# A change to a kernel

A Trainium2 kernel in raw Bass. Each change is traced through the code before it is run; then its result is given, and at the end why.

## The inputs

The reference program's inputs, by name, type and shape:

~~~text
x: float32 [6250, 256]
src: int32 [106250]
dst: int32 [106250]
edge_weight: float32 [106250]
L0_gnn_weight: float32 [256, 256]
L0_gnn_hop_logits: float32 [2]
L1_gnn_eps: float32 []
L1_gnn_W1: float32 [256, 512]
L1_gnn_b1: float32 [512]
L1_gnn_g1: float32 [512]
L1_gnn_beta1: float32 [512]
L1_gnn_W2: float32 [512, 1024]
L1_gnn_b2: float32 [1024]
L1_gnn_g2: float32 [1024]
L1_gnn_beta2: float32 [1024]
L1_gnn_W3: float32 [1024, 512]
L1_gnn_b3: float32 [512]
L1_gnn_g3: float32 [512]
L1_gnn_beta3: float32 [512]
L1_gnn_W4: float32 [512, 256]
L1_gnn_b4: float32 [256]
~~~

## The kernel

This version passes the check below. Parts that the changes do not touch are left out, as marked.

~~~python
from contextlib import ExitStack
import concourse.bass as bass
from concourse import mybir
F32 = mybir.dt.float32
F32R = mybir.dt.float32r
I32 = mybir.dt.int32
ALU = mybir.AluOpType
ACT = mybir.ActivationFunctionType
AX_X = mybir.AxisListType.X
P = 128
N = 6250
D = 256
E = 106250
DH = D // P
LN_EPS = 1e-5
BN_EPS = 1e-5
GT = 8
GROUPS = -(-E // (GT * P))
TILES = GROUPS * GT
RING = 4
WIN = P
CT = 4
CN = CT * P
FULL = N // CN
CHUNKS = FULL + 1
TAIL = N - FULL * CN
NT = FULL * CT + 1
ROWS = NT * P
QT = 4
QUADS = TILES // QT
COPIES = QT
ZR = -(-(N + P) // (QUADS // 4))
SPARE = ZR * (QUADS // 4)
FAR = 65536.0
H1, H2, H3 = 512, 1024, 512
K1, K2, K3, K4 = D // P, H1 // P, H2 // P, H3 // P
assert TAIL <= P and FULL % 2 == 0 and GROUPS % RING == 0 and GT == 2 * QT and SPARE >= ROWS
assert SPARE % (CHUNKS * ZR) == 0 and ZR <= P
def over_chunks(eng, step):
    for q in range(2):
        step(0, q, CT, True)
    with eng.Fori(1, FULL // 2) as i:
        for q in range(2):
            step(i, q, CT, False)
    step(FULL // 2, 0, 1, False)
def over_groups(eng, step):
    for q in range(RING):
        step(0, q, True, False)
    with eng.Fori(1, GROUPS // RING - 1) as i:
        for q in range(RING):
            step(i, q, False, False)
    for q in range(RING):
        step(GROUPS // RING - 1, q, False, True)
def over_quads(eng, step):
    for q in range(4):
        step(0, q, True, False)
    with eng.Fori(1, QUADS // 4 - 1) as i:
        for q in range(4):
# ... lines 59 to 64 stand in the diff
        def sb(name, shape, dt=F32):
            return ctx.enter_context(nc.sbuf_tensor(name, shape, dt))
        def both(name, n):
            with nc.sbuf_tensor(name, [P, n], F32) as a:
                pass
            return a, sb(name + "_r", [P, n], F32R)
        def sem(name):
            return ctx.enter_context(nc.semaphore(name))
        def dram(name, shape):
            return nc.dram_tensor(name, shape, F32, kind="Internal").ap()
        table = [dram("table_hop1", (ROWS, D)), dram("table_hop2", (ROWS, D)), dram("table_gin", (ROWS, D))]
        copies = [[dram(f"hop{h + 1}_copy{k}", (SPARE, D)) for k in range(COPIES)] for h in range(2)]
        x1_dram = dram("x1_dram", (ROWS, D))
        z2_dram = dram("z2_dram", (CHUNKS * P, K3 * CN))
        big = sb("big", [P, K2 * N])
        sum_b, sum_r = both("sum_b", DH * ROWS)
        edge_buf, edge_r = both("edge_buf", 5 * TILES)
        work, work_r = both("work", 8 * CT * D)
        w1_all, w1_r = both("w1", K1 * H1)
        w1_sb = w1_all[:, :].rearrange("p (k m) -> p k m", k=K1)
        w4_sb = sb("w4_sb", [P, K4, D])
        iota = sb("iota", [P, WIN])
        ident = sb("ident", [P, P])
        ones = sb("ones", [P, P])
        acc_b = sum_b[:, :].rearrange("p (h n) -> p h n", h=DH)
        z = big[:, :].rearrange("p (m n) -> p m n", m=K2)
        src_all = edge_buf[:, 0:TILES]
        dst_all = edge_buf[:, TILES:2 * TILES]
        dst_loc = edge_buf[:, 2 * TILES:3 * TILES]
        w_all = edge_buf[:, 3 * TILES:4 * TILES]
        to_all = edge_buf[:, 4 * TILES:5 * TILES].bitcast(I32)
        rows = work[:, 0:2 * GT * D].rearrange("p (s t d) -> p s t d", s=2, t=GT)
        onehot = work[:, 2 * GT * D:2 * GT * (D + WIN)].rearrange("p (s t w) -> p s t w", s=2, t=GT)
        dst_i = work[:, 0:TILES].bitcast(I32)
# ... lines 99 to 107 stand in the diff
            return big[:, at[0] - 2 * n:at[0]]
        window = place(D).rearrange("p (s d) -> p s d", s=2)
        same = place(QT * P).rearrange("p (s t e) -> p s t e", s=2, t=QT)
        hot = place(QT * P).rearrange("p (s t e) -> p s t e", s=2, t=QT)
        mix = place(QT * P).rearrange("p (s t e) -> p s t e", s=2, t=QT)
        msgs = place(QT * D).rearrange("p (s t d) -> p s t d", s=2, t=QT)
        hr, nr = [place(CT * D).rearrange("p (s t d) -> p s t d", s=2, t=CT) for _ in range(2)]
        wg_sb = place(DH * D // 2).rearrange("p (k m) -> p k m", k=DH)
        zeros = place(D // 2)
        at[0] += NT * D
        x_res = big[:, at[0] - NT * D:at[0]]
        before = big[:, at[0]:at[0] + P]
        same_src = big[:, at[0] + P:at[0] + (1 + QT) * P].rearrange("p (t e) -> p t e", e=P)
        assert at[0] + (1 + QT) * P <= K2 * N
        base_bc = sb("base_bc", [P, GROUPS])
        reach = sb("reach", [P, 2])
        base_i = sb("base_i", [1, GROUPS], I32)
# ... lines 125 to 134 left out
        hw = sb("hw", [P, 8])
# ... lines 136 to 147 left out
        b4_bc = sb("b4_bc", [P, D])
        stats = edge_buf[:, 4 * CN:4 * CN + K3 * CHUNKS * 6].rearrange("p (m c s) -> p m c s", m=K3, c=CHUNKS)
        at = [4 * CN + K3 * CHUNKS * 6]
# ... lines 151 to 153 left out
        assert at[0] + 10 * K3 + K1 * H1 <= 5 * TILES and 3 * K3 * CN <= DH * ROWS
# ... lines 155 to 159 left out
        w2_raw, w3_raw = [work[:, K2 * H2:2 * K2 * H2].rearrange("p (k m) -> p k m", k=kk) for kk in (K2, K3)]
# ... lines 161 to 167 left out
        x1_in = sum_b[:, 2 * K4 * CN:2 * K4 * CN + 2 * CT * D].rearrange("p (s t d) -> p s t d", s=2, t=CT)
        o_out = sum_b[:, 2 * K4 * CN + 2 * CT * D:2 * K4 * CN + 4 * CT * D].rearrange("p (s t d) -> p s t d", s=2, t=CT)
        ps = ctx.enter_context(nc.psum_tensor("ps", [P, 8, 512], F32))
        ps_rows = [ps[:, 2 * s:2 * s + 2, :].rearrange("p b (t d) -> p (b t) d", d=D) for s in range(2)]
# ... lines 172 to 174 left out
        ps_msg = [ps[:, 4 + 2 * s:6 + 2 * s, :].rearrange("p b (t d) -> p (b t) d", d=D) for s in range(2)]
# ... lines 176 to 178 left out
        consts_made = sem("consts_made")
# ... lines 180 to 183 left out
        edges_ready = sem("edges_ready")
# ... lines 185 to 188 left out
        zeros2_stored = sem("zeros2_stored")
        hop_done = sem("hop_done")
        window_in = [sem("window_in0"), sem("window_in1")]
# ... lines 192 to 202 left out
        scattered = [sem(f"scattered{k}") for k in range(COPIES)]
# ... lines 204 to 236 left out
        sup_mm = sem("sup_mm")
        sup_rows = sem("sup_rows")
        sup_stored = [sem(f"sup_stored{q}") for q in range(2)]
        t2_in = [sem(f"t2_in{q}") for q in range(2)]
        t2_half = sem("t2_half")
        t2_other = sem("t2_other")
        t2_rows = sem("t2_rows")
        t2_stored = [sem(f"t2_stored{q}") for q in range(2)]
# ... lines 245 to 250 stand in the diff
        c_other = sem("c_other")
        c_sum = sem("c_sum")
        c_x1 = sem("c_x1")
        c_turned = sem("c_turned")
        c_cols = sem("c_cols")
        z_mm = [sem(f"z{n}_mm") for n in range(3)]
        z_evac = [sem(f"z{n}_evac") for n in range(3)]
        z_stat = [sem(f"z{n}_stat") for n in range(3)]
# ... lines 259 to 283 left out
        def rows_of(t, c, tiles):
            return t[bass.ds(c * CN, tiles * P), :].rearrange("(t p) d -> p t d", p=P)
        def x_rows(c, tiles):
            return x_res[:, bass.ds(c * CT * D, tiles * D)]
        def x_tile(c, t):
            return x_res[:, bass.ds(c * CT * D + t * D, D)]
        def base_of(c, tiles):
            return acc_b[:, :, bass.ds(c * CN, tiles * P)]
        def as_base(buf, tiles):
            return buf[:, 0:tiles, :].rearrange("p t d -> p (t d)").rearrange("p (h n) -> p h n", h=DH)
        def zero_rows(eng, h, i, s):
            for k in range(COPIES):
                eng.dma_start(copies[h][k][bass.ds(i * ZR, ZR), :], zeros[0:ZR, :]).then_inc(s, 16)
        def is_near(eng):
            eng.wait_ge(edges_ready, 1)
            return eng.value_load(reach_i[0:1, 0:1], min_val=0, max_val=N) < WIN
        @block.sync
        def _(sp):
            sp.dma_start(dst_i, dst_t).then_inc(edges_in, 16)
            sp.dma_start(dst_gi[0:GROUPS, :], dst_g).then_inc(edges_in, 16)
# ... lines 304 to 313 left out
            def ln0(i, q, tiles, first):
# ... lines 315 to 317 left out
                if tiles == CT:
                    to = x_rows(c, tiles).rearrange("p (t d) -> p t d", d=D)
                    sp.dma_start(to, rows_of(x, c, tiles)).then_inc(ln_in[0][q], 16)
                else:
                    sp.wait_ge(ln_pad, 1)
                    sp.dma_start(x_rows(c, 1)[0:TAIL, :], x[FULL * CN:N, :]).then_inc(ln_in[0][q], 16)
                if first and q == 0:
                    sp.wait_ge(zeroed, 1)
                n = SPARE // CHUNKS
                for k in range(COPIES):
                    sp.dma_start(copies[0][k][bass.ds(c * n, n), :].rearrange("(p a) d -> p a d", p=ZR),
# ... lines 329 to 334 stand in the diff
                    sp.wait_ge(s, n)
                def load(i, q, first, last):
                    if q % 2 == 0:
                        g = 2 * i + q // 2
                        par = q // 2
                        base = sp.value_load(base_i[0:1, bass.ds(g, 1)], min_val=0, max_val=ROWS - WIN)
                        if not first:
                            sp.wait_ge(msg_mm, off + 4 * i + q - 2)
# ... lines 343 to 356 stand in the diff
                    sp.dma_start(parts[:, q, k, 0:tiles, :], rows_of(copies[h][k], 2 * i + q, tiles)).then_inc(s[q], 16)
            hop(0, [(sup_stored[0], 16 * (FULL // 2 + 1)), (sup_stored[1], 16 * (FULL // 2))])
            def t2(i, q, tiles, first):
# ... lines 360 to 367 stand in the diff
                load_parts(1, i, q, tiles, ln_in[1])
            over_chunks(sp, mid_in)
            sp.wait_ge(c_x1, CHUNKS)
            sp.dma_start(x1_dram.rearrange("(t p) d -> p t d", p=P),
                         x_res.rearrange("p (t d) -> p t d", d=D)).then_inc(x1_stored, 16)
            sp.wait_ge(hop_done, 3)
            sp.dma_start(w2_raw, W2.rearrange("(k p) m -> p k m", p=P)).then_inc(w2_in, 16)
            def z2_save(i, q, tiles, first):
                n = CN if tiles == CT else TAIL
# ... lines 377 to 381 left out
            over_chunks(sp, z2_save)
            sp.wait_ge(z_mm[1], K3 * CHUNKS)
            sp.dma_start(w3_raw, W3.rearrange("(k p) m -> p k m", p=P)).then_inc(w3_in, 16)
            for h in range(2):
                sp.wait_ge(z2_stored[h], 16 * CHUNKS)
# ... lines 387 to 392 left out
            over_chunks(sp, z2_load)
            sp.wait_ge(z_mm[2], K4 * CHUNKS)
            sp.wait_ge(x1_stored, 16)
            def last(i, q, tiles, first):
                if not first:
                    sp.wait_ge(o_ready, 2 * i + q - 1)
                sp.dma_start(x1_in[:, q, 0:tiles, :], rows_of(x1_dram, 2 * i + q, tiles)).then_inc(x1_loaded[q], 16)
            over_chunks(sp, last)
            sp.wait_ge(o_stored[0], 16 * (FULL // 2 + 1))
            sp.wait_ge(o_stored[1], 16 * (FULL // 2))
        @block.gpsimd
        def _(pool):
            pool.memset(ident[:, :], 0.0).then_inc(consts_made, 1)
            pool.wait_ge(consts_made, 1)
            pool.affine_select(out=ident[:, :], in_=ident[:, :], compare_op=ALU.not_equal, fill=1.0, base=0,
# ... lines 408 to 413 stand in the diff
                               pattern=[[-1, P]], channel_multiplier=1).then_inc(consts_made, 1)
            pool.iota(spare_row[:, :], pattern=[[0, 1]], base=N, channel_multiplier=1,
                      allow_small_or_imprecise_dtypes=True).then_inc(consts_made, 1)
            pool.wait_ge(dst_cast, 1)
            t0 = TILES - GT
            pool.affine_select(out=dst_all[:, t0:TILES], in_=dst_all[:, t0:TILES], compare_op=ALU.is_ge, fill=FAR,
                               base=E - 1 - t0 * P, pattern=[[-P, GT]], channel_multiplier=-1).then_inc(dst_masked, 1)
            def support(i, q, tiles, first):
                c = 2 * i + q
                pool.wait_ge(ln_h[0], c + 1)
                pool.tensor_copy(base_of(c, tiles), as_base(hr[:, q], tiles)).then_inc(h_kept, 1)
                pool.wait_ge(sup_rows, c + 1)
                pool.sem_inc(scatter_opened, 1)
                pool.dma_start(rows_of(table[0], c, tiles), nr[:, q, 0:tiles, :]).then_inc(sup_stored[q], 16)
            over_chunks(pool, support)
            near = is_near(pool)
            def far_hop(h, sums):
                with pool.Fori(0, TILES) as t:
                    n = h * TILES + t
                    pool.wait_ge(far_src, n + 1)
                    pool.sem_inc(scatter_opened, 1)
                    pool.indirect_dma_start(rows[:, 0, 0, :], None, table[h],
# ... lines 436 to 438 left out
                    pool.indirect_dma_start(sums, bass.IndirectOffsetOnAxis(to_ring[:, 0, 0:1], 0),
                                            msgs[:, 0, 0, :], None, compute_op=ALU.add).then_inc(far_done, 16)
            def scatter_hop(h, sums_ready):
                off = h * QUADS
                for s, n in sums_ready:
                    pool.wait_ge(s, n)
                def scatter(i, q, first, last):
                    u = 4 * i + q
                    pool.wait_ge(msg_done, off + u + 1)
                    pool.wait_ge(to_staged, off + u + 1)
                    pool.sem_inc(scatter_opened, 1)
                    for t in range(QT):
                        if not (first and q == 0):
                            pool.wait_ge(scattered[t], 16 * (off + u))
                            pool.sem_inc(scatter_opened, 1)
                        pool.indirect_dma_start(copies[h][t], bass.IndirectOffsetOnAxis(to_ring[:, q, t:t + 1], 0),
                                                msgs[:, q % 2, t, :], None, compute_op=ALU.add).then_inc(scattered[t], 16)
# ... lines 456 to 461 stand in the diff
                pool.wait_ge(loaded[q], 16 * COPIES * (i + 1))
                pool.tensor_tensor(parts[:, q, 2, 0:tiles, :], parts[:, q, 2, 0:tiles, :], parts[:, q, 3, 0:tiles, :],
                                   ALU.add).then_inc(done_, 1)
            def add_base(i, q, tiles, first):
                c = 2 * i + q
                add_parts(i, q, tiles, ln_in[1], c_quarter)
                pool.wait_ge(c_quarter, c + 1)
                to = as_base(parts[:, q, 2], tiles)
# ... lines 470 to 478 stand in the diff
                for s, n in table_ready:
                    pool.wait_ge(s, n)
                def gather(i, q, first, last):
                    par = q % 2
                    pool.wait_ge(idx_ready, off + RING * i + q + 1)
                    if not (first and q < 2):
                        pool.wait_ge(mm_done, off + RING * i + q - 1)
                    pool.sem_inc(gather_opened, 1)
                    for t in range(GT):
                        pool.indirect_dma_start(rows[:, par, t, :], None, table[2],
# ... lines 489 to 491 left out
                with pool.Else():
                    with pool.Fori(0, QUADS // 4) as i:
                        pool.dma_start(copies[0][0][bass.ds(i * ZR, ZR), :], zeros[0:ZR, :]).then_inc(far_zeroed, 16)
                    pool.wait_ge(far_zeroed, 16 * (QUADS // 4))
                    far_hop(2, copies[0][0])
                    pool.wait_ge(far_done, 16 * 3 * TILES)
                    with pool.Fori(0, NT) as b:
                        pool.dma_start(rows[:, 0, 1, :], copies[0][0][bass.ds(b * P, P), :]).then_inc(far_back, 16)
# ... lines 500 to 503 left out
            for loaded, raw, (hi, lo), kk in ((None, w1_sb, w1_split, K1), (w2_in, w2_raw, w2_split, K2),
# ... lines 505 to 509 left out
                for k in range(kk):
# ... lines 511 to 513 left out
                    pool.tensor_tensor(lo[:, k, :], raw[:, k, :], hi[:, k, :].bitcast(F32), ALU.subtract).then_inc(w_split, 1)
        @block.scalar
        def _(act):
            act.wait_ge(prep, 2)
            act.activation(hw[:, 0:2], lg[:, :], ACT.Exp, bias=hw[:, 3:4]).then_inc(act_small, 1)
# ... lines 519 to 527 left out
            def ln0(i, q, tiles, first):
# ... lines 529 to 532 left out
                ln_std_and_norm(0, i, q, tiles, hr)
# ... lines 534 to 537 left out
            over_chunks(act, ln0)
            near = is_near(act)
            def first_hop(h):
                off = h * QUADS
                def stage_src(i, q, first):
# ... lines 543 to 545 left out
                    act.wait_ge(edges_ready, 1)
# ... lines 547 to 562 left out
                def stage_to(i, q, first):
# ... lines 564 to 566 left out
                    if not first:
                        for t in range(QT):
                            act.wait_ge(scattered[t], 16 * (off + u - 3))
                    act.wait_ge(edges_ready, 1)
                    act.copy(to_ring[:, q, :], to_all[:, bass.ds(u * QT, QT)]).then_inc(to_staged, 1)
                def step(i, q, first, last):
                    take_mix(i, q, first)
                    if not (first and q == 0):
                        take_msgs(i if q > 0 else i - 1, (q - 1) % 4, first)
# ... lines 576 to 595 stand in the diff
                if not first:
                    act.wait_ge(ln_stored[q], 16 * i)
                    act.wait_ge(c_turned, c - 1)
                ln_std_and_norm(1, i, q, tiles, nr)
                act.wait_ge(ln_h[1], c + 1)
                act.dma_start(rows_of(table[2], c, tiles), nr[:, q, 0:tiles, :]).then_inc(ln_stored[q], 16)
                act.wait_ge(c_turned, c + 1)
                act.activation(acc_b[:, :, bass.ds(c * CN, tiles * P)], ps_cols[q][:, :, 0:tiles * P], ACT.Copy,
                               scale=eps_sb[:, 1:2]).then_inc(c_cols, 1)
            over_chunks(act, mid)
            def fill(i, q, first, last):
# ... lines 607 to 609 left out
                act.wait_ge(edges_ready, 1)
# ... lines 611 to 613 left out
            with act.Else():
                act.wait_ge(edges_ready, 1)
# ... lines 616 to 625 left out
            over_chunks(act, z1)
# ... lines 627 to 666 left out
            with act.Fori(1, FULL // 2 - 1) as i:
# ... lines 668 to 690 left out
            with act.Fori(1, FULL // 2) as i:
# ... lines 692 to 704 left out
            def store(i, q, tiles):
                c = 2 * i + q
                act.wait_ge(o_ready, c + 1)
                if tiles == CT:
                    act.dma_start(rows_of(out, c, tiles), o_out[:, q, :, :]).then_inc(o_stored[q], 16)
# ... lines 710 to 714 left out
            with act.Fori(1, FULL // 2) as i:
# ... lines 716 to 723 left out
        def _(dve):
            small = [0]
            def chain(ins):
                small[0] += 1
                ins.then_inc(dve_small, 1)
                dve.wait_ge(dve_small, small[0])
            dve.memset(zeros, 0.0).then_inc(zeroed, 1)
            dve.memset(x_tile(FULL, 0)[96:P, :], 0.0).then_inc(ln_pad, 1)
            dve.wait_ge(edges_in, 64)
            dve.tensor_copy(dst_all, dst_i).then_inc(dst_cast, 1)
            chain(dve.tensor_copy(src_all, src_i))
            dve.wait_ge(vectors_in, 16 * 12)
            dve.tensor_tensor(hw[:, 2:3], lg[:, 0:1], lg[:, 1:2], ALU.max).then_inc(prep, 1)
            dve.wait_ge(prep, 1)
            dve.tensor_scalar(hw[:, 3:4], hw[:, 2:3], -1.0, None, ALU.mult).then_inc(prep, 1)
# ... lines 739 to 745 stand in the diff
            dve.wait_ge(prep_mm, 1)
# ... lines 747 to 752 stand in the diff
            by_group = [a.rearrange("p (g t) -> p g t", t=GT) for a in (dst_loc, dst_all)]
            chain(dve.tensor_tensor(by_group[0], by_group[1], base_bc[:, :].unsqueeze(2).to_broadcast([P, GROUPS, GT]),
                                    ALU.subtract))
            dve.wait_ge(act_small, 1)
            chain(dve.tensor_tensor(hw[:, 4:5], hw[:, 0:1], hw[:, 1:2], ALU.add))
            chain(dve.reciprocal(hw[:, 5:6], hw[:, 4:5]))
            chain(dve.tensor_scalar(hw[:, 6:8], hw[:, 0:2], hw[:, 5:6], None, ALU.mult))
            dve.memset(done[:, :], 0.0).then_inc(edges_ready, 1)
            near = is_near(dve)
            def ln_coefficients(n, i, q, tiles):
# ... lines 763 to 773 left out
                dve.tensor_scalar(lve[:, q, 0:tiles], lmv[:, q, 0:tiles, 1], LN_EPS, None, ALU.add).then_inc(ln_var[n], 1)
# ... lines 775 to 777 left out
                dve.scalar_tensor_tensor(out=lnm[:, q, 0:tiles], in0=lmv[:, q, 0:tiles, 0], scalar=-1.0,
                                         in1=lrs[:, q, 0:tiles], op0=ALU.mult, op1=ALU.mult).then_inc(ln_coef[n], 1)
# ... lines 780 to 795 left out
            over_chunks(dve, ln0_step)
            support(FULL // 2, 0, 1)
            def far_hop(h):
                with dve.Fori(0, TILES) as t:
                    n = h * TILES + t
# ... lines 801 to 806 left out
                    else:
                        added, read, weight = dst_all, src_all, ones[:, 0:1]
                        dve.tensor_scalar(src_ring[:, 0, 0:1], added[:, col], float(N), None, ALU.min).then_inc(far_step, 1)
                    dve.tensor_scalar(from_any[:, :], read[:, col], float(N - 1), None, ALU.min).then_inc(far_src, 1)
                    dve.wait_ge(far_turned, n + 1)
                    dve.wait_ge(far_step, 4 * n + 1)
                    dve.tensor_scalar(same[:, 0, 0, :], ps_src[0][:, 0, :], src_ring[:, 0, 0:1], weight,
                                      ALU.is_equal, ALU.mult).then_inc(far_same, 1)
                    dve.scalar_tensor_tensor(out=same_src[:, 0, :], in0=ps_src[0][:, 0, :], scalar=src_ring[:, 0, 0:1],
                                             in1=before, op0=ALU.is_equal, op1=ALU.mult,
# ... lines 817 to 819 left out
                    dve.tensor_scalar(to, src_ring[:, 0, 0:1], -1.0, spare_row[:, 0:1], ALU.mult, ALU.add).then_inc(far_step, 1)
                    dve.wait_ge(far_step, 4 * n + 3)
                    dve.scalar_tensor_tensor(out=to, in0=dup[:, 0, 0:1], scalar=1.0, in1=to,
                                             op0=ALU.min, op1=ALU.mult).then_inc(far_step, 1)
                    dve.wait_ge(far_step, 4 * n + 4)
                    dve.tensor_tensor(to_ring[:, 0, 0:1], src_ring[:, 0, 0:1], to, ALU.add)
# ... lines 826 to 828 left out
            def first_hop(h):
                off = h * QUADS
                def step(i, q, first, last):
                    u = 4 * i + q
                    par = q % 2
                    cols = bass.ds(u * QT, QT)
                    dve.wait_ge(src_turned, off + u + 1)
                    if not (first and q < 2):
                        dve.wait_ge(mix_mm, off + u - 1)
                    for t in range(QT):
                        dve.tensor_scalar(same[:, par, t, :], ps_src[par][:, t, :], src_all[:, bass.ds(u * QT + t, 1)],
                                          w_all[:, bass.ds(u * QT + t, 1)], ALU.is_equal, ALU.mult)
                    loc = dst_loc[:, cols].unsqueeze(2).to_broadcast([P, QT, WIN])
                    nodes = iota[:, :].unsqueeze(1).to_broadcast([P, QT, WIN])
                    dve.tensor_tensor(hot[:, par], nodes, loc, ALU.is_equal).then_inc(same_done, 1)
                    if h == 0:
                        for t in range(QT):
                            last_ = dve.scalar_tensor_tensor(out=same_src[:, t, :], in0=ps_src[par][:, t, :],
                                                             scalar=src_all[:, bass.ds(u * QT + t, 1)], in1=before,
                                                             op0=ALU.is_equal, op1=ALU.mult, accum_out=dup[:, q, t:t + 1])
                        last_.then_inc(dup_found, 1)
                        to = dup_to[:, q, :]
                        dve.tensor_scalar(to, src_all[:, cols], -1.0, spare_row[:, 0:1], ALU.mult, ALU.add).then_inc(to_step, 1)
                        dve.wait_ge(dup_found, u + 1)
                        dve.wait_ge(to_step, 2 * u + 1)
                        dve.scalar_tensor_tensor(out=to, in0=dup[:, q, :], scalar=1.0, in1=to,
# ... lines 855 to 865 stand in the diff
                c = 2 * i + q
                dve.wait_ge(loaded[q], 16 * COPIES * (i + 1))
                dve.tensor_tensor(parts[:, q, 0, 0:tiles, :], parts[:, q, 0, 0:tiles, :], parts[:, q, 1, 0:tiles, :],
                                  ALU.add).then_inc(half, 1)
                dve.wait_ge(half, c + 1)
                dve.wait_ge(other, c + 1)
                dve.tensor_tensor(to, parts[:, q, 0, 0:tiles, :], parts[:, q, 2, 0:tiles, :], ALU.add).then_inc(done_, 1)
            first_hop(0)
            def t2(i, q, tiles, first):
                c = 2 * i + q
                if not first:
                    dve.wait_ge(t2_stored[q], 16 * i)
                    dve.wait_ge(t2_kept, c - 1)
                sum_parts(i, q, tiles, t2_in, t2_half, t2_other, hr[:, q, 0:tiles, :], t2_rows)
                dve.wait_ge(t2_rows, c + 1)
                to = base_of(c, tiles)
                dve.scalar_tensor_tensor(out=to, in0=as_base(hr[:, q], tiles), scalar=hw[:, 6:7], in1=to,
# ... lines 883 to 890 stand in the diff
            def mid(i, q, tiles, first):
                c = 2 * i + q
                to = parts[:, q, 0, 0:tiles, :]
                sum_parts(i, q, tiles, ln_in[1], c_half, c_other, to, c_sum)
                dve.wait_ge(c_sum, c + 1)
                x1 = x_rows(c, tiles)
                dve.scalar_tensor_tensor(out=x1, in0=to.rearrange("p t d -> p (t d)"), scalar=0.0, in1=x1,
                                         op0=ALU.max, op1=ALU.add).then_inc(c_x1, 1)
                dve.wait_ge(c_x1, c + 1)
# ... lines 900 to 902 left out
            over_chunks(dve, mid)
            dve.wait_ge(c_cols, CHUNKS)
            def build(i, q, first):
# ... lines 906 to 908 left out
                loc = dst_loc[:, bass.ds(g * GT, GT)].unsqueeze(2).to_broadcast([P, GT, WIN])
                nodes = iota[:, :].unsqueeze(1).to_broadcast([P, GT, WIN])
                dve.tensor_tensor(onehot[:, q % 2], nodes, loc, ALU.is_equal).then_inc(onehot_ready, 1)
            def add(i, q, first):
                g = RING * i + q
                par = q % 2
                base = dve.value_load(base_i[0:1, bass.ds(g, 1)], min_val=0, max_val=ROWS - WIN)
# ... lines 916 to 918 left out
                to = acc_b[:, :, bass.ds(base, WIN)]
                dve.tensor_tensor(to, to, ps[:, 2 * par:2 * par + 2, 0:WIN], ALU.add).then_inc(evac_done, 1)
            def gin(i, q, first, last):
                if not (last and q == RING - 1):
                    build(i if q < RING - 1 else i + 1, (q + 1) % RING, first and q < RING - 1)
                add(i, q, first)
            with dve.If(near):
                build(0, 0, True)
                over_groups(dve, gin)
                dve.wait_ge(evac_done, GROUPS)
            with dve.Else():
                far_hop(2)
                with dve.Fori(0, NT) as b:
                    dve.wait_ge(far_cols, b + 1)
                    to = acc_b[:, :, bass.ds(b * P, P)]
                    dve.tensor_tensor(to, to, ps[:, 0:2, 0:P], ALU.add).then_inc(far_added, 1)
# ... lines 935 to 942 left out
            def bn_vectors(n):
                m = M[n]
                dve.wait_ge(z_stat[n], m * CHUNKS)
# ... lines 946 to 949 left out
                dve.tensor_scalar(bn[:, 1, 0:m], mv[:, 0:m, 1], BN_EPS, None, ALU.add).then_inc(bn_step[n], 1)
                dve.wait_ge(bn_std[n], 1)
                chain(dve.reciprocal(bn[:, 3, 0:m], bn[:, 2, 0:m]))
                chain(dve.tensor_tensor(bn[:, 4, 0:m], bn[:, 3, 0:m], gvec[n][:, :], ALU.mult))
                chain(dve.tensor_tensor(bn[:, 7, 0:m], mv[:, 0:m, 0], bn[:, 4, 0:m], ALU.mult))
                chain(dve.tensor_tensor(bn[:, 5, 0:m], tvec[n][:, :], bn[:, 7, 0:m], ALU.subtract))
                chain(dve.tensor_scalar(bn[:, 6, 0:m], bn[:, 5, 0:m], 1.0, None, ALU.add))
                dve.memset(done[:, :], 0.0).then_inc(bn_ready[n], 1)
            def split_sums(i, q, tiles):
                w = CN if tiles == CT else TAIL
                c = 2 * i + q
                for k in range(K1):
# ... lines 962 to 969 left out
                    dve.tensor_tensor(a0[:, k, 1, 0:w], of, a0[:, k, 0, 0:w].bitcast(F32), ALU.subtract).then_inc(sums_split, 1)
# ... lines 971 to 975 left out
            with dve.Fori(1, FULL // 2) as i:
# ... lines 977 to 984 left out
            chain(dve.tensor_tensor(b4_bc[:, :], b4_bc[:, :], ps[:, 2, 0:D], ALU.subtract))
# ... lines 986 to 991 left out
            def elu_split(n, k, c, w, to, K):
# ... lines 993 to 999 left out
                dve.tensor_tensor(to[:, 1, 0:w], y, to[:, 0, 0:w].bitcast(F32), ALU.subtract).then_inc(a_done[n], 1)
# ... lines 1001 to 1011 left out
            with dve.Fori(1, FULL // 2) as i:
# ... lines 1013 to 1032 left out
            dve.wait_ge(z_mm[1], K3 * CHUNKS)
            for h in range(2):
                dve.wait_ge(z2_stored[h], 16 * CHUNKS)
# ... lines 1036 to 1038 left out
            with dve.Fori(1, FULL // 2) as i:
# ... lines 1040 to 1047 left out
            dve.wait_ge(z_mm[2], K4 * CHUNKS)
# ... lines 1049 to 1054 left out
            def result(i, q, tiles, first):
# ... lines 1056 to 1059 left out
                bias = b4_bc[:, :].unsqueeze(1).to_broadcast([P, tiles, D])
                dve.tensor_tensor(to, to, bias, ALU.add).then_inc(o_b4, 1)
# ... lines 1062 to 1064 left out
                dve.tensor_tensor(o_out[:, q, 0:tiles, :], ps_rows[q][:, 0:tiles, :], to, ALU.add).then_inc(o_ready, 1)
# ... lines 1066 to 1072 left out
            with dve.Fori(2, FULL // 2) as i:
# ... lines 1074 to 1081 left out
        def _(pe):
            pe.wait_ge(dve_small, 6)
            for a in range(2):
                mm = pe.matmul(ps[:, a, 0:GROUPS], ones[0:GROUPS, :], diag[0:GROUPS, a, 0:GROUPS], start=True, stop=True)
# ... lines 1086 to 1088 left out
            def turn(i, q, tiles, of, ready, free, done_, first):
# ... lines 1090 to 1093 left out
                for t in range(tiles):
                    for a in range(DH):
                        mm = pe.transpose(ps_cols[q][:, a, t * P:(t + 1) * P], of[:, q, t, a * P:(a + 1) * P], ident[:, :])
                mm.then_inc(done_, 1)
            def support(i, q, tiles, first):
                c = 2 * i + q
                turn(i, q, tiles, hr, ln_h[0], h_cols, h_turned, first)
# ... lines 1101 to 1103 left out
                for t in range(tiles):
                    for a in range(DH):
                        mm = pe.matmul(ps_rows[q][:, t, :], stage[:, q, a, t * P:(t + 1) * P], wg_sb[:, a, :],
                                       start=(a == 0), stop=(a == DH - 1))
                mm.then_inc(sup_mm, 1)
            over_chunks(pe, support)
            pe.wait_ge(sup_rows, CHUNKS)
            def far_hop(h):
                with pe.Fori(0, TILES) as t:
                    n = h * TILES + t
# ... lines 1114 to 1118 left out
            def first_hop(h):
                off = h * QUADS
# ... lines 1121 to 1150 left out
                def step(i, q, first, last):
                    mix_edges(i, q, first)
                    if not (first and q == 0):
                        messages(i if q > 0 else i - 1, (q - 1) % 4, first)
                    if not (last and q > 1):
                        turn_src(i if q < 2 else i + 1, (q + 2) % 4, False)
                with pe.If(near):
                    for q in range(2):
                        turn_src(0, q, True)
                    over_quads(pe, step)
                    messages(QUADS // 4 - 1, 3, False)
# ... lines 1162 to 1166 left out
            over_chunks(pe, lambda i, q, tiles, first: turn(i, q, tiles, nr, ln_h[1], c_cols, c_turned, first))
            def group(i, q, first, last):
# ... lines 1169 to 1174 left out
                for t in range(GT):
                    for a in range(DH):
                        mm = pe.matmul(ps[:, 2 * par + a, 0:WIN], rows[:, par, t, a * P:(a + 1) * P],
# ... lines 1178 to 1181 left out
            with pe.Else():
                far_hop(2)
                with pe.Fori(0, NT) as b:
                    pe.wait_ge(far_back, 16 * b + 16)
                    for a in range(DH):
# ... lines 1187 to 1209 left out
            over_chunks(pe, z1)
            pe.wait_ge(z_evac[0], K2 * CHUNKS)
            for k in range(K4):
                mm = pe.matmul(ps[:, 2, 0:D], ones[:, :], w4_sb[:, k, :], start=(k == 0), stop=(k == K4 - 1))
# ... lines 1214 to 1226 left out
            over_chunks(pe, z2)
            pe.wait_ge(z_evac[1], K3 * CHUNKS)
# ... lines 1229 to 1243 left out
            over_chunks(pe, z3)
            pe.wait_ge(z_evac[2], K4 * CHUNKS)
# ... lines 1246 to 1256 left out
            over_chunks(pe, last)
def kernel(**inputs):
# ... lines 1259 to 1267 left out
    def by_tile(a, mode):
        return np.pad(np.asarray(a), (0, TILES * P - E), mode=mode).reshape(TILES, P).T
# ... lines 1270 to 1274 left out
    give("dst_g", np.pad(np.asarray(inputs["dst"]), (0, TILES * P - E), mode="edge").reshape(GROUPS, GT * P))
# ... lines 1276 to 1285 left out
    give("b4", np.broadcast_to(np.asarray(inputs["L1_gnn_b4"]), (P, D)))
    args.append(nc.dram_tensor("out_0_dram", (N, D), F32, kind="ExternalOutput").ap())
# ... lines 1288 to 1290 left out
~~~

## The check

Each version is built for the chip and then run in the instruction-level simulator with its race detector on. The run must end, and the outputs must be finite and agree with the reference within bounds. A version can fail by a data race, a semaphore race, a deadlock, NaN or inf, wrong values, a read of memory that it has not written, or a refusal by the build. The simulator fills memory that was never written with NaN and refuses most reads of bytes that still belong to an earlier tile.

## Change 1, to the kernel above

~~~diff
--- before.py
+++ after.py
@@ -59,6 +59,31 @@
             step(i, q, False, False)
     for q in range(4):
         step(QUADS // 4 - 1, q, False, True)
+def rest_of_table(eng, extra):
+    for q in range(4):
+        extra(0, q, CT, True)
+    with eng.Fori(1, CHUNKS - 3) as i:
+        for q in range(4):
+            extra(i, q, CT, False)
+    for q in range(4):
+        extra(CHUNKS - 3, q, 1, False)
+def over_quads_and_table(eng, step, extra, behind=lambda q: None):
+    for q in range(4):
+        step(0, q, True, False)
+        extra(0, q, CT, True)
+    with eng.Fori(1, CHUNKS - 3) as i:
+        for q in range(4):
+            step(i, q, False, False)
+            extra(i, q, CT, False)
+    for q in range(4):
+        step(CHUNKS - 3, q, False, False)
+        extra(CHUNKS - 3, q, 1, False)
+    with eng.Fori(CHUNKS - 2, QUADS // 4 - 1) as i:
+        for q in range(4):
+            behind(q)
+            step(i, q, False, False)
+    for q in range(4):
+        step(QUADS // 4 - 1, q, False, True)
 def gnn(nc, x, src_t, dst_t, dst_g, w_t, wg, logits, eps, W1, b1, g1, be1, W2, b2, g2, be2,
         W3, b3, g3, be3, W4, b4, out):
     with ExitStack() as ctx:
@@ -99,9 +124,10 @@
         dst_gi = work[:, TILES:TILES + GT * P].bitcast(I32)
         src_i = work[:, TILES + GT * P:2 * TILES + GT * P].bitcast(I32)
         diag = work[:, 3 * TILES:3 * TILES + 2 * P].rearrange("p (a b) -> p a b", a=2)
+        made = work[:, 3 * TILES + 2 * P:3 * TILES + 2 * P + GROUPS]
         stage = work[:, 8 * CT * D - 2 * DH * CN:8 * CT * D].rearrange("p (s h n) -> p s h n", s=2, h=DH)
         parts = work[:, :].rearrange("p (s k t d) -> p s k t d", s=2, k=COPIES, t=CT)
-        assert 3 * TILES + 2 * P <= 8 * CT * D - 2 * DH * CN
+        assert 3 * TILES + 2 * P + GROUPS <= 8 * CT * D - 2 * DH * CN
         at = [0]
         def place(n, **dims):
             at[0] += 2 * n
@@ -245,6 +271,12 @@
         w_scaled = sem("w_scaled")
         h_kept = sem("h_kept")
         t2_kept = sem("t2_kept")
+        rest_in = sem("rest_in")
+        rest_half = sem("rest_half")
+        rest_other = sem("rest_other")
+        rest_rows = sem("rest_rows")
+        rest_kept = sem("rest_kept")
+        rest_stored = sem("rest_stored")
         x1_stored = sem("x1_stored")
         c_quarter = sem("c_quarter")
         c_half = sem("c_half")
@@ -329,6 +361,14 @@
                                  zeros[0:ZR, :].unsqueeze(1).to_broadcast([ZR, n // ZR, D])).then_inc(zeros_stored, 16)
             over_chunks(sp, ln0)
             near = is_near(sp)
+            def rest_load(i, q, tiles, first):
+                if q == 0:
+                    if first:
+                        sp.wait_ge(t2_rows, 2)
+                    else:
+                        sp.wait_ge(rest_rows, i)
+                    for k in range(COPIES):
+                        sp.dma_start(parts[:, 0, k, 0:tiles, :], rows_of(copies[0][k], i + 2, tiles)).then_inc(rest_in, 16)
             def hop(h, table_ready):
                 off = h * QUADS
                 for s, n in table_ready:
@@ -343,14 +383,24 @@
                         sp.dma_start(window[:, par, :], table[h][bass.ds(base, WIN), :]).then_inc(window_in[par], 16)
                     elif h == 0 and q == 1:
                         zero_rows(sp, 1, i, zeros2_stored)
+                def table_of_step(i, q, tiles, first):
+                    rest_load(i, q, tiles, first)
+                    if q == 0 and not first:
+                        sp.wait_ge(rest_stored, 16 * i)
+                def whole_table(q):
+                    if q == 2:
+                        sp.wait_ge(rest_stored, 16 * (CHUNKS - 2))
                 with sp.If(near):
-                    over_quads(sp, load)
+                    if h == 0:
+                        over_quads(sp, load)
+                    else:
+                        over_quads_and_table(sp, load, table_of_step, whole_table)
                 with sp.Else():
                     if h == 0:
                         with sp.Fori(0, QUADS // 4) as i:
                             zero_rows(sp, 1, i, zeros2_stored)
                     else:
-                        sp.wait_ge(edges_ready, 1)
+                        rest_of_table(sp, rest_load)
                 sp.wait_ge(hop_done, h + 1)
             def load_parts(h, i, q, tiles, s):
                 for k in range(COPIES):
@@ -360,8 +410,9 @@
                 if not first:
                     sp.wait_ge(t2_rows, 2 * i + q - 1)
                 load_parts(0, i, q, tiles, t2_in)
-            over_chunks(sp, t2)
-            hop(1, [(t2_stored[0], 16 * (FULL // 2 + 1)), (t2_stored[1], 16 * (FULL // 2))])
+            for q in range(2):
+                t2(0, q, CT, True)
+            hop(1, [(t2_stored[0], 16), (t2_stored[1], 16)])
             def mid_in(i, q, tiles, first):
                 if not first:
                     sp.wait_ge(c_x1, 2 * i + q - 1)
@@ -408,6 +459,8 @@
                                pattern=[[-1, P]], channel_multiplier=1).then_inc(consts_made, 1)
             pool.memset(ones[:, :], 1.0).then_inc(consts_made, 1)
             pool.iota(iota[:, :], pattern=[[1, WIN]], base=0, channel_multiplier=0,
+                      allow_small_or_imprecise_dtypes=True).then_inc(consts_made, 1)
+            pool.iota(made, pattern=[[CN, GROUPS // 2], [0, 2]], base=CN, channel_multiplier=0,
                       allow_small_or_imprecise_dtypes=True).then_inc(consts_made, 1)
             pool.wait_ge(consts_made, 3)
             pool.affine_select(out=before, in_=ones[:, :], compare_op=ALU.is_gt, fill=0.0, base=0,
@@ -456,6 +509,10 @@
                 with pool.If(near):
                     over_quads(pool, scatter)
                 with pool.Else():
+                    if h == 1:
+                        for s in t2_stored:
+                            pool.wait_ge(s, 16)
+                        pool.wait_ge(rest_stored, 16 * (CHUNKS - 2))
                     far_hop(h, copies[h][0])
                 pool.wait_ge(hop_done, h + 1)
             def add_parts(i, q, tiles, loaded, done_):
@@ -470,9 +527,9 @@
                 pool.tensor_tensor(to, to, base_of(c, tiles), ALU.add).then_inc(c_other, 1)
             scatter_hop(0, [(zeros_stored, 16 * COPIES * CHUNKS), (sup_stored[0], 16 * (FULL // 2 + 1)),
                             (sup_stored[1], 16 * (FULL // 2))])
-            over_chunks(pool, lambda i, q, tiles, first: add_parts(i, q, tiles, t2_in, t2_other))
-            scatter_hop(1, [(zeros2_stored, 16 * COPIES * (QUADS // 4)), (t2_stored[0], 16 * (FULL // 2 + 1)),
-                            (t2_stored[1], 16 * (FULL // 2))])
+            for q in range(2):
+                add_parts(0, q, CT, t2_in, t2_other)
+            scatter_hop(1, [(zeros2_stored, 16 * COPIES * (QUADS // 4))])
             over_chunks(pool, add_base)
             def gather_hop(table_ready):
                 off = 0
@@ -576,20 +633,30 @@
                     if not (last and q > 0):
                         stage_src(i if q == 0 else i + 1, (q + 3) % 4, first and q == 0)
                     stage_to(i, q, first)
+                def rest_store(i, q, tiles, first):
+                    if q == 3:
+                        act.wait_ge(rest_rows, i + 1)
+                        act.dma_start(rows_of(table[1], i + 2, tiles), hr[:, 0, 0:tiles, :]).then_inc(rest_stored, 16)
                 with act.If(near):
                     for q in range(3):
                         stage_src(0, q, True)
-                    over_quads(act, step)
+                    if h == 0:
+                        over_quads(act, step)
+                    else:
+                        over_quads_and_table(act, step, rest_store)
                     take_msgs(QUADS // 4 - 1, 3, False)
                 with act.Else():
                     act.wait_ge(edges_ready, 1)
+                    if h == 1:
+                        rest_of_table(act, rest_store)
                 act.wait_ge(hop_done, h + 1)
             first_hop(0)
             def t2(i, q, tiles, first):
                 c = 2 * i + q
                 act.wait_ge(t2_rows, c + 1)
                 act.dma_start(rows_of(table[1], c, tiles), hr[:, q, 0:tiles, :]).then_inc(t2_stored[q], 16)
-            over_chunks(act, t2)
+            for q in range(2):
+                t2(0, q, CT, True)
             first_hop(1)
             def mid(i, q, tiles, first):
                 c = 2 * i + q
@@ -739,7 +806,7 @@
             chain(dve.tensor_scalar(eps_sb[:, 1:2], eps_sb[:, 0:1], 1.0, None, ALU.add))
             chain(dve.tensor_reduce(ends[0:GROUPS, 0:1], dst_gi[0:GROUPS, :], AX_X, ALU.min))
             chain(dve.tensor_reduce(ends[0:GROUPS, 1:2], dst_gi[0:GROUPS, :], AX_X, ALU.max))
-            dve.wait_ge(consts_made, 6)
+            dve.wait_ge(consts_made, 7)
             for a in range(2):
                 chain(dve.tensor_scalar(diag[0:GROUPS, a, 0:GROUPS], ident[0:GROUPS, 0:GROUPS], ends[0:GROUPS, a:a + 1],
                                         None, ALU.mult))
@@ -747,6 +814,9 @@
             chain(dve.tensor_scalar(base_bc[:, :], ps[:, 0, 0:GROUPS], float(ROWS - WIN), None, ALU.min))
             chain(dve.tensor_copy(base_i[:, :], base_bc[0:1, :]))
             chain(dve.tensor_tensor(diag[:, 0, 0:GROUPS], ps[:, 1, 0:GROUPS], base_bc[:, :], ALU.subtract))
+            chain(dve.tensor_tensor(diag[:, 1, 0:GROUPS], base_bc[:, :], made, ALU.subtract))
+            chain(dve.scalar_tensor_tensor(out=diag[:, 0, 0:GROUPS], in0=diag[:, 1, 0:GROUPS], scalar=float(2 * WIN - 1),
+                                           in1=diag[:, 0, 0:GROUPS], op0=ALU.add, op1=ALU.max))
             chain(dve.tensor_reduce(reach[:, 0:1], diag[:, 0, 0:GROUPS], AX_X, ALU.max))
             chain(dve.tensor_copy(reach_i[:, :], reach[0:1, 0:1]))
             dve.wait_ge(dst_masked, 1)
@@ -855,11 +925,38 @@
                                                  op0=ALU.min, op1=ALU.mult).then_inc(to_step, 1)
                         dve.wait_ge(to_step, 2 * u + 2)
                         dve.tensor_tensor(to_all[:, cols], src_all[:, cols], to, ALU.add).then_inc(to_found, 1)
+                def rest_rows_of(i, q, tiles, first):
+                    part = [parts[:, 0, k, 0:tiles, :] for k in range(COPIES)]
+                    rows_ = hr[:, 0, 0:tiles, :]
+                    if q == 0:
+                        dve.wait_ge(rest_in, 16 * COPIES * (i + 1))
+                        dve.tensor_tensor(part[0], part[0], part[1], ALU.add).then_inc(rest_half, 1)
+                    elif q == 1:
+                        dve.tensor_tensor(part[2], part[2], part[3], ALU.add).then_inc(rest_other, 1)
+                    elif q == 2:
+                        dve.wait_ge(rest_half, i + 1)
+                        dve.wait_ge(rest_other, i + 1)
+                        if first:
+                            dve.wait_ge(t2_stored[0], 16)
+                        else:
+                            dve.wait_ge(rest_stored, 16 * i)
+                        dve.tensor_tensor(rows_, part[0], part[2], ALU.add).then_inc(rest_rows, 1)
+                    else:
+                        dve.wait_ge(rest_rows, i + 1)
+                        to = base_of(i + 2, tiles)
+                        dve.scalar_tensor_tensor(out=to, in0=as_base(hr[:, 0], tiles), scalar=hw[:, 6:7], in1=to,
+                                                 op0=ALU.mult, op1=ALU.add).then_inc(rest_kept, 1)
                 with dve.If(near):
-                    over_quads(dve, step)
+                    if h == 0:
+                        over_quads(dve, step)
+                    else:
+                        over_quads_and_table(dve, step, rest_rows_of)
                     for t in range(COPIES):
                         dve.wait_ge(scattered[t], 16 * (off + QUADS))
                 with dve.Else():
+                    if h == 1:
+                        rest_of_table(dve, rest_rows_of)
+                        dve.wait_ge(rest_kept, CHUNKS - 2)
                     far_hop(h)
                 dve.memset(done[:, :], 0.0).then_inc(hop_done, 1)
             def sum_parts(i, q, tiles, loaded, half, other, to, done_):
@@ -883,8 +980,9 @@
                                          op0=ALU.mult, op1=ALU.add).then_inc(t2_kept, 1)
             dve.wait_ge(h_kept, CHUNKS)
             dve.wait_ge(h_turned, CHUNKS)
-            over_chunks(dve, t2)
-            dve.wait_ge(t2_kept, CHUNKS)
+            for q in range(2):
+                t2(0, q, CT, True)
+            dve.wait_ge(t2_kept, 2)
             dve.tensor_scalar(w_all, w_all, hw[:, 7:8], None, ALU.mult).then_inc(w_scaled, 1)
             dve.wait_ge(w_scaled, 1)
             first_hop(1)
~~~

### Trace

1. Hunks in order.
- Two loop helpers, `rest_of_table` and `over_quads_and_table`.
- `made`: 104 columns of `work`, plus a changed assert.
- Six semaphores, `rest_*`.
- Sync: `rest_load` into `parts[:, 0]`, waits on `rest_stored`, hop 1 starting after two chunks.
- Pool: an iota into `made`, far-path waits, `add_parts` for two chunks only, fewer waits before scatter 1.
- Scalar: `rest_store` from `hr[:, 0]` to `table[1]`.
- Vector: `consts_made` 7, two chained ops on `diag`, `rest_rows_of`, t2 for two chunks, `t2_kept` 2.

2. Constants. GROUPS = 104, TILES = 832, QUADS = 208 (52 trips of four), CN = 512, FULL = 12, CHUNKS = 13, ROWS = 6272, ZR = 123, SPARE = 6396.
The new loop runs trip 0, trips 1..9, trip 10 with one tile, trips 11..50, then 51. That makes 52 trips, matching `over_quads`, which the tensor and Pool streams still use.
Extras cover chunk `i + 2`: 2..11 with four tiles, 12 with one. With t2's chunks 0 and 1, all 13 appear once. Chunk 12 reads rows 6144..6271 of `copies[0][k]`, inside 6396.

3. `made`. It spans columns 2752..2855 of `work`. `src_i` ends at 2688, `diag` ends at 2752, and `stage` starts at 6144, so it is clear of all three. The iota yields 52 x 2 = 104 values, 512*(g//2 + 1), at most 26624 and exact in fp32.
Pool increments of `consts_made` are ident memset, ident select, ones, iota, made, before, spare_row: seven. `dve.wait_ge(consts_made, 7)` covers the write before the read. The inner `wait_ge(consts_made, 3)` still names the ones memset, since the new increment comes after the third.

4. Reach arithmetic. `diag[:, 1]` is rewritten after `dve.wait_ge(prep_mm, 1)`; is the tensor engine's read of it finished? `prep_mm` follows both matmuls by name, though its increment line is left out. The old code already rewrote `diag[:, 0]` there, and the new op follows that one.
The next op gives max(base - made + 255, old reach). The new term stays below 128 exactly when base + 128 <= made. The max with the non-negative old reach keeps the int in `min_val=0`; the new term's top, 6144 - 512 + 255 = 5887, is under N.
The chain adds two to `dve_small`. The visible outside wait is `pe.wait_ge(dve_small, 6)`, whose six counts (src, eps, two ends, two diag) come before the additions.

5. Does a window load at trip i read unstored rows of `table[1]`? The near test bounds the window by row 512*(i + 1), so it needs chunks 0..i.
- Trip 0, q = 0: chunks 0 and 1 stored through `[(t2_stored[0], 16), (t2_stored[1], 16)]`; needs chunk 0.
- Trip 1, q = 0: no rest wait passed yet; needs chunks 0 and 1, both there.
- Trip 5, q = 0: the preceding wait was `rest_stored` 64 in trip 4, so chunks 2..5 are stored; needs through 5.
- Trip 10, q = 2: the wait for 160 precedes it, chunks through 11.
- Trip 11, q = 0: bound 6144, chunks through 11. `whole_table(2)` then waits 176 before q = 2, covering chunk 12 before trip 12.
A store in flight during the q = 0 load of trip i targets chunk i + 1, which is disjoint. The bound is exact, with no slack at q = 0, and it holds.

6. `rest_stored` is one semaphore for eleven DMAs. The DMA page of the Trainium skill warns that two in-flight DMAs on one semaphore can fill each other's count. Store i needs `rest_rows` i + 1, and the vector stream produces that only after `dve.wait_ge(rest_stored, 16 * i)`. One store flies at a time. `rest_in` likewise: four loads, the full 64*(i + 1) awaited before `rest_half`, and the next loads wait on `rest_rows`.

7. Reuse of `parts[:, 0]` = `work[0:4096]`. The first rest load waits `t2_rows` 2, after both chunks' sums, which depended on `t2_half` and `t2_other`. Later loads wait `rest_rows` i; that sum waited on both halves, so all four parts have been read. The printed near-path operands of hop 1 (window, same, hot, mix, msgs) lie in `big`. In the far path the Pool gather writes `rows[:, 0, 0]`, overlapping `parts`; its new wait `rest_stored` 176 follows every sum.

8. `hr[:, 0]`. Trip 0's write waits `t2_stored[0]` 16 and comes after `t2_kept` 2. Later writes wait `rest_stored` 16*i. The same-engine reader, `rest_kept`, has no wait in the near path before the next write. Between them `dve.wait_ge(rest_half, i + 1)` names a later vector instruction; the PSUM page states that the VectorE queue is strict FIFO, and the increment fires on completion, so the older read is finished. The read of `hr` after its write has `rest_rows`, and the in-place half sums have theirs.

9. Is `acc_b` complete for Pool's `add_base`? The near path does not wait on `rest_kept`, but the last update is at trip 10 q = 3, and forty-one further trips and the `hop_done` memset follow it on the same queue. Pool waits `hop_done` 2. The earlier `h_kept` wait at CHUNKS covers every base column.

10. Deadlock, trip i. Vector at (i, 0) waits `rest_in`; sync issues it after load(i, 0), which needs messages through quad 4i - 3. Tensor step 4i - 2 does those from vector output already made at (i-1, 2).
Vector at (i, 2) waits `rest_stored` 16*i; scalar reaches that store after step (i-1, 3), needing mix 4i - 1 (vector done) and messages 4i - 2, whose window was loaded at (i-1, 2). Sync reached that load after `rest_stored` 16*(i-1), which does not depend on it.
Scalar's `rest_rows` i + 1 wait at q = 3 follows take_mix(i, 3), hence vector (i, 3), hence the sum is already issued. No cycle is found. Some ring waits inside take_mix and stage_src are left out.

11. Far branch. Sync loads, vector sums and scalar stores cycle on `rest_rows` and `rest_stored`; Pool waits for both t2 stores and 176 before gathering. Vector waits `rest_kept` 11. This closes too.

12. Removed Pool waits on `t2_stored`: near scatter reads `msgs` and `to_ring` and adds into `copies[1]`, guarded by `msg_done`, `to_staged`, `scattered` and `zeros2_stored`. The last `hr` store precedes later overlays of `big` through sync's 176 wait, the windows, `scattered` and `hop_done`. Six extra semaphores cannot be summed against the 256 on the core, of which some are reserved, from the printed lines.

13. Weighing. Sum order stays (0+1)+(2+3) and the scale is still `hw[:, 6:7]`, so values should not move. The riskiest new access is the window read of `table[1]` while its tail is still being stored; `sp.wait_ge(rest_stored, 16 * i)` with the base + 128 <= made term closes it. No fault was found; the residual doubt is in left-out waits and the two-dimensional iota pattern onto a flat output. A pass is forecast.

Verdict before the run: it passes the check (chance of passing: 86 in 100).

### Result

The version passed the check.

## Why change 1 passed

A near version failed with a data race:

~~~text
RaceCondition: Single-core race (core 0)
READ(table_hop2) without proper synchronization with prior op WRITE(table_hop2) that updates rest_stored to 176, but this READ only waited on rest_stored >= 160. Both are SDMA packets (numbered per (queue, engine) ring, over the whole run, in the order their producers registered them): prior is packets on HWDGE queue of Activation (qActDynamicHW) engines 0,1,2,3,4,5,6,7,8,9,10,11,12,13,14,15 (#12 on engine 0); current is packets on HWDGE queue of SP (qSPDynamicHW) engines 0,1,2,3,4,5,6,7,8,9,10,11,12,13,14,15 (#548 on engine 0): different DMA queues, and nothing but a waited semaphore orders p [cut]
[cut]
~~~

From that version to this one:

~~~diff
--- before.py
+++ after.py
@@ -68,5 +68,5 @@
     for q in range(4):
         extra(CHUNKS - 3, q, 1, False)
-def over_quads_and_table(eng, step, extra):
+def over_quads_and_table(eng, step, extra, behind=lambda q: None):
     for q in range(4):
         step(0, q, True, False)
@@ -81,4 +81,5 @@
     with eng.Fori(CHUNKS - 2, QUADS // 4 - 1) as i:
         for q in range(4):
+            behind(q)
             step(i, q, False, False)
     for q in range(4):
@@ -387,9 +388,12 @@
                     if q == 0 and not first:
                         sp.wait_ge(rest_stored, 16 * i)
+                def whole_table(q):
+                    if q == 2:
+                        sp.wait_ge(rest_stored, 16 * (CHUNKS - 2))
                 with sp.If(near):
                     if h == 0:
                         over_quads(sp, load)
                     else:
-                        over_quads_and_table(sp, load, table_of_step)
+                        over_quads_and_table(sp, load, table_of_step, whole_table)
                 with sp.Else():
                     if h == 0:
~~~

The change lets hop 1 load windows of `table[1]` while its later chunks are still being stored, so the easiest break is a window load meeting an unfinished store. Through trip 11 two things keep it right, after the two `t2_stored` waits for chunks 0 and 1. The extra `diag` term admits the near path only when base + 128 <= `made`, so trip i reads below row 512*(i + 1). And `sp.wait_ge(rest_stored, 16 * i)` in trips 1 to 10 puts those chunks in DRAM first.

That series stops at 160. The eleventh store, of chunk 12 (rows 6144 to 6271), raises `rest_stored` to 176. Without another wait, sync goes through trips 11 to 51 knowing only 160, and from trip 12 a window may reach chunk 12. The near version's message says just that: a READ of `table_hop2` "only waited on rest_stored >= 160" against the WRITE that updates it to 176, on the queues of SP and Activation. The message does not name the trip.

`whole_table` adds `sp.wait_ge(rest_stored, 16 * (CHUNKS - 2))` = 176 at q = 2 of trip 11, before any trip-12 load. The deciding rule, in the message and in the DMA page, is that only a waited completion semaphore orders DMAs on the different queues of SP and Activation.

On a chip. No chip run of this version is shown, and a pass in the simulator leaves that open.

The trace in hindsight. The forecast was right. Step 5 decided it: it walked trips 0, 1, 5, 10 and 11 and found the 176 wait ahead of trip 12. Step 13's "`sp.wait_ge(rest_stored, 16 * i)` with the base + 128 <= made term closes it" is false as a closing: those waits end at 160, and chunk 12 needs the 176 wait of `whole_table`, which step 5 had named. The pass settles, for the simulator, the two-dimensional iota onto `made`, the count of semaphores and the ring waits of step 10, which rested partly on left-out lines. Step 4 also leaned on a left-out `prep_mm` increment. Whether the run entered the far branch of step 11 is not shown; the near version's read after a wait for 160 fits the near path.

To carry over. When a loop's per-trip waits release a table piece by piece and the loop that produces it ends early, check that the consumer still waits for the final store's count (here 176, not 160) before its first read of the last piece.
